# A change to a kernel

A Trainium2 kernel in Tile for eight cores. Each change is traced through the code before it is run; then its result is given, and at the end why.

## The inputs

From the reference program:

~~~python
kernel_name = 'mk_sandwich_d1_jaxref_r8_1c8e9f'
_drawn_inputs = setup_float32
def setup_float32(seed: int=0):
    np.random.seed(seed)
    _w = jnp.asarray
    def _L0_attn_setup():
        import jax, jax.numpy as jnp
        import numpy as np
        import math
        D_MODEL = 256
        N_HEADS = 16
        D_HEAD = 128
        BATCH = 2
        SEQ = 256
        key = jax.random.key(0)
        ks = jax.random.split(key, 5)
        std = 0.02
        x = jax.random.normal(ks[0], (BATCH, SEQ, D_MODEL), dtype=jnp.float32)
        W_Q = std * jax.random.normal(ks[1], (N_HEADS, D_HEAD, D_MODEL), dtype=jnp.float32)
        W_K = std * jax.random.normal(ks[2], (N_HEADS, D_HEAD, D_MODEL), dtype=jnp.float32)
        W_V = std * jax.random.normal(ks[3], (N_HEADS, D_HEAD, D_MODEL), dtype=jnp.float32)
        W_O = std * jax.random.normal(ks[4], (N_HEADS, D_MODEL, D_HEAD), dtype=jnp.float32)
        return {'x': x, 'W_Q': W_Q, 'W_K': W_K, 'W_V': W_V, 'W_O': W_O}
    _L0_attn_in = _L0_attn_setup()
    def _L0_ffn_setup():
        import jax, jax.numpy as jnp
        import numpy as np
        TOP_K = 8
        key = jax.random.key(0)
        k1, k2, k3 = jax.random.split(key, 3)
        B, S, H, E = (4, 512, 256, 64)
        hidden_states = jax.random.normal(k1, (B, S, H), dtype=jnp.float32)
        router_weight = jax.random.normal(k2, (E, H), dtype=jnp.float32)
        router_bias = jnp.zeros((E,), dtype=jnp.float32)
        expert_bias = jax.random.normal(k3, (E, H), dtype=jnp.float32) * 0.1
        return {'hidden_states': hidden_states, 'router_weight': router_weight, 'router_bias': router_bias, 'expert_bias': expert_bias}
    _L0_ffn_in = _L0_ffn_setup()
    _d = {'L0_attn_x': _L0_attn_in['x'], 'L0_attn_W_Q': _L0_attn_in['W_Q'], 'L0_attn_W_K': _L0_attn_in['W_K'], 'L0_attn_W_V': _L0_attn_in['W_V'], 'L0_attn_W_O': _L0_attn_in['W_O'], 'L0_ffn_router_weight': _L0_ffn_in['router_weight'], 'L0_ffn_router_bias': _L0_ffn_in['router_bias'], 'L0_ffn_expert_bias': _L0_ffn_in['expert_bias']}
    _x0 = _d['L0_attn_x']
    _d['L0_attn_x'] = jax.random.normal(jax.random.fold_in(jax.random.key(0), 1), (4, 256, 256), dtype=_x0.dtype)
    del _x0
    return _d
def setup_float32(seed=0):
    import zlib
    import numpy as np
    out = dict(_drawn_inputs(seed))
    spreads = {'L0_ffn_router_bias': (0.0, 0.1)}
    factors = {}
    for name, (base, spread) in spreads.items():
        noise = np.random.default_rng([zlib.crc32(name.encode()), seed]).standard_normal(out[name].shape)
        drawn = base * np.exp(spread * noise) if base else spread * noise
        out[name] = jnp.asarray(drawn.astype(out[name].dtype))
    for name, factor in factors.items():
        out[name] = (out[name] * factor).astype(out[name].dtype)
    return out
def setup_inputs():
    return {k: jnp.asarray(v).astype(jnp.bfloat16) for k, v in setup_float32(0).items()}
~~~

## The kernel

This version passes the check below.

~~~python
import math
import concourse.bass as bass
from concourse import mybir
from concourse.bass import Dst, RemoteDMATransfer
from concourse.kernels.custom_comms.operand import get_peer_info
from concourse.libnrt import ArmIdentity
from concourse.masks import make_identity
FP32 = mybir.dt.float32
BF16 = mybir.dt.bfloat16
ACT = mybir.ActivationFunctionType
ALU = mybir.AluOpType
AX = mybir.AxisListType
EPS = 1e-5
N_ARMS = 128
def input_shard_spec():
    return {
        "L0_attn_x": ("core_a", None, None),
        "L0_attn_W_Q": (("core_b", "hbm"), None, None),
        "L0_attn_W_K": (("core_b", "hbm"), None, None),
        "L0_attn_W_V": (("core_b", "hbm"), None, None),
        "L0_attn_W_O": (("core_b", "hbm"), None, None),
    }
def peers_of(arm):
    base = arm.logical - arm.logical % 8
    by_logical = {}
    for k in range(N_ARMS):
        a = ArmIdentity(k, n=N_ARMS)
        by_logical[a.logical] = a
    return [get_peer_info(arm.pa, by_logical[base + r].pa) for r in range(8)]
def split_mask(masks, per):
    free = 0xFFFF
    out = [0] * len(masks)
    for i in sorted(range(len(masks)), key=lambda i: bin(masks[i]).count("1")):
        got = 0
        for e in range(16):
            if got < per and (free & masks[i]) >> e & 1:
                out[i] |= 1 << e
                free &= ~(1 << e)
                got += 1
        assert got == per
    return out
def kernel(tc, ins, outs):
    nc = tc.nc
    x, out = ins["L0_attn_x"], outs[0]
    wq, wk, wv, wo = (ins["L0_attn_W_" + n] for n in "QKVO")
    wr, rb, eb = ins["L0_ffn_router_weight"], ins["L0_ffn_router_bias"], ins["L0_ffn_expert_bias"]
    H, T, scale = 4, 4, 1.0 / math.sqrt(128.0)
    E_ = mybir.EngineType
    with (
        tc.sbuf_pool(name="cst", bufs=1) as cst,
        tc.sbuf_pool(name="wrk", bufs=4) as wrk,
        tc.sbuf_pool(name="sml", bufs=6) as sml,
        tc.psum_pool(name="ps", bufs=2) as ps,
        tc.manual_schedule(engines={E_.PE, E_.Activation, E_.DVE, E_.Pool, E_.SP}),
    ):
        xr = cst.tile([128, T, 256], BF16, name="xr")
        xf = x.rearrange("b s d -> (b s) d")
        xl = xf.rearrange("(t p) d -> p t d", p=128)
        qk_nat = [cst.tile([128, 2, 2, 256], BF16, name="qk_nat%d" % i) for i in range(2)]
        v_nat = cst.tile([128, H, 256], BF16, name="v_nat")
        o_nat = cst.tile([128, H, 2, 128], BF16, name="o_nat")
        wr_sb = cst.tile([64, 256], BF16, name="wr_sb")
        eb_sb = cst.tile([64, 256], BF16, name="eb_sb")
        rb_sb = cst.tile([128, 64], BF16, name="rb_sb")
        xo = cst.tile([128, 256], BF16, name="xo")
        def load_qk(eng, i, n, w):
            eng.dma_start(out=qk_nat[i][:, n], in_=w[2 * i:2 * i + 2].rearrange("h e d -> e h d"))
        nc.sync.dma_start(out=xr[:, 0:2], in_=xl[:, 0:2])
        load_qk(nc.scalar, 0, 0, wq)
        nc.sync.dma_start(out=xr[:, 2:4], in_=xl[:, 2:4])
        load_qk(nc.scalar, 0, 1, wk)
        load_qk(nc.sync, 1, 0, wq)
        load_qk(nc.sync, 1, 1, wk)
        nc.scalar.preload_act_table_set("natural_log_exp_and_others")
        nc.sync.dma_start(out=v_nat[:], in_=wv.rearrange("h e d -> e h d"))
        nc.sync.dma_start(out=o_nat[:], in_=wo.rearrange("h (p j) e -> p h j e", j=2))
        nc.sync.dma_start(out=wr_sb[:], in_=wr[:, :])
        nc.sync.dma_start(out=eb_sb[:], in_=eb[:, :])
        nc.sync.dma_start(out=rb_sb[:], in_=rb[:].unsqueeze(0).to_broadcast([128, 64]))
        pid = nc.sync.partition_id()
        xv = xf.rearrange("(t q r) d -> q t r d", q=4, r=32)
        nc.sync.dma_start(
            out=xo[:], in_=xv[bass.ds(pid % 4, 1)].rearrange("q t r d -> (q t) r d"))
        epst = cst.tile([128, 1], FP32, name="epst")
        nc.vector.memset(epst[:], EPS)
        ident = cst.tile([128, 128], BF16, name="ident")
        make_identity(nc, ident[:])
        mask = cst.tile([128, 256], FP32, name="mask")
        nc.gpsimd.memset(mask[:], 0.0)
        nc.gpsimd.affine_select(
            out=mask[:, 128:256], in_=mask[:, 128:256], compare_op=ALU.is_ge, fill=-1e9,
            base=0, pattern=[[-1, 128]], channel_multiplier=1)
        identf = cst.tile([128, 128], FP32, name="identf")
        nc.gpsimd.tensor_copy(identf[:], ident[:])
        recv = cst.tile([128, 4, 256], BF16, name="recv")
        fin = [cst.tile([128, 4, 256], BF16, name="fin%d" % a) for a in range(2)]
        for a in range(2):
            nc.gpsimd.memset(fin[a][:], 0.0)
        with tc.collective(
            replica_groups=[list(range(8))], shared_outs=[recv[:], fin[0][:], fin[1][:]], sems=4
        ) as cc:
            sem_b = [cc.sems[0], cc.sems[1]]
            sem_f = [cc.sems[2], cc.sems[3]]
            def mm():
                return ps.tile([128, 512], FP32, name="mm", tag="mm", bufs=2)
            def mmb(tag="mm"):
                return ps.tile([128, 1024], BF16, name="mmb", tag=tag, bufs=2 if tag == "mm" else 1)
            xT = [cst.tile([128, 2, 256], BF16, name="xT%d" % b) for b in range(2)]
            xn = cst.tile([128, T, 256], BF16, name="xn")
            mv = [cst.tile([128, 2, 2], FP32, name="mv%d" % b) for b in range(2)]
            rstd = [cst.tile([128, 2], FP32, name="rstd%d" % b) for b in range(2)]
            def ln_stats(i):
                st = sml.tile([128, 6], FP32, name="st")
                nc.vector.bn_stats(st[:], xr[:, i])
                nc.vector.bn_aggr(mv[i // 2][:, i % 2], st[:])
            def ln_rstd(b):
                lnv = sml.tile([128, 2], FP32, name="lnv")
                nc.scalar.activation(lnv[:], mv[b][:, :, 1], ACT.Ln, bias=epst[:])
                nc.scalar.activation(rstd[b][:], lnv[:], ACT.Exp, scale=-0.5)
            def ln_apply(b):
                for t in range(2):
                    nc.vector.tensor_scalar(
                        xn[:, 2 * b + t], xr[:, 2 * b + t], mv[b][:, t, 0:1], rstd[b][:, t:t + 1],
                        op0=ALU.subtract, op1=ALU.mult)
            def ln_transpose(b):
                p = mmb()
                pv = p[:, 0:512].rearrange("p (c t s) -> p c t s", c=2, t=2)
                for t in range(2):
                    for c in range(2):
                        nc.tensor.transpose(
                            pv[:, c, t], xn[:, 2 * b + t, c * 128:(c + 1) * 128], ident[:])
                nc.vector.tensor_copy(xT[b].rearrange("p c s -> p (c s)"), p[:, 0:512])
            qkT = [cst.tile([128, 2, 2, 2, 128], BF16, name="qkT%d" % i) for i in range(2)]
            vT = cst.tile([128, 2, H, 128], BF16, name="vT")
            oT = cst.tile([128, H, 128, 2], BF16, name="oT")
            def qk_transpose(i):
                p = mmb("po" if i else "mm")
                pv = p.rearrange("p (n h c e) -> p n h c e", n=2, h=2, c=2)
                for n in range(2):
                    if i == 0:
                        warm_up(6)
                    for h in range(2):
                        for c in range(2):
                            nc.tensor.transpose(
                                pv[:, n, h, c], qk_nat[i][:, n, h, c * 128:(c + 1) * 128], ident[:])
                (nc.vector.tensor_copy if i else nc.scalar.copy)(
                    qkT[i].rearrange("p n h c e -> p (n h c e)"), p[:])
            def v_transpose():
                p = mmb()
                pv = p.rearrange("p (c h e) -> p c h e", c=2, h=H)
                for h in range(H):
                    for c in range(2):
                        nc.tensor.transpose(
                            pv[:, c, h], v_nat[:, h, c * 128:(c + 1) * 128], ident[:])
                nc.vector.tensor_copy(vT.rearrange("p c h e -> p (c h e)"), p[:])
            def o_transpose():
                p = mmb("po")
                pv = p.rearrange("p (h j d) -> p h j d", h=H, j=2)
                for h in range(H):
                    for j in range(2):
                        nc.tensor.transpose(pv[:, h, j], o_nat[:, h, j], ident[:])
                nc.scalar.copy(oT[:], pv.rearrange("p h j d -> p h d j"))
            U = 2 * H
            qk = {}
            vt = {}
            pS = {}
            Pn = {}
            PT = {}
            pTp = {}
            zT = {}
            po = {}
            stage = [[cst.tile([128, 256], BF16, name="stage%d%d" % (b, t)) for t in range(2)]
                     for b in range(2)]
            def st_qk(u):
                b, h = divmod(u, H)
                p = mm()
                for n in range(2):
                    for c in range(2):
                        nc.tensor.matmul(
                            p[:, n * 256:(n + 1) * 256], qkT[h // 2][:, n, h % 2, c], xT[b][:, c],
                            start=c == 0, stop=c == 1)
                qk[u] = wrk.tile([128, 512], BF16, name="qk")
                (nc.vector.tensor_copy if u == 1 else nc.scalar.copy)(qk[u][:], p[:])
            def st_v(t):
                p = mm()
                for c in range(2):
                    nc.tensor.matmul(
                        p[:], xT[t // 2][:, c, t % 2 * 128:(t % 2 + 1) * 128],
                        vT[:, c].rearrange("p h e -> p (h e)"), start=c == 0, stop=c == 1)
                vt[t] = cst.tile([128, 512], BF16, name="v%d" % t)
                nc.vector.tensor_copy(vt[t][:], p[:])
            def st_s(u):
                p = ps.tile([128, 384], FP32, name="pS", tag="pS")
                q, k = qk[u][:, 0:256], qk[u][:, 256:512]
                nc.tensor.matmul(p[:, 0:128], q[:, 0:128], k[:, 0:128], start=True, stop=True)
                nc.tensor.matmul(p[:, 128:384], q[:, 128:256], k, start=True, stop=True)
                nm = sml.tile([128, 2], FP32, name="nm")
                nc.vector.tensor_tensor_reduce(
                    p[:, 0:128], p[:, 0:128], mask[:, 128:256], -scale, 3e38,
                    op0=ALU.add, op1=ALU.min, accum_out=nm[:, 0:1])
                nc.vector.tensor_tensor_reduce(
                    p[:, 128:384], p[:, 128:384], mask[:], -scale, 3e38,
                    op0=ALU.add, op1=ALU.min, accum_out=nm[:, 1:2])
                pS[u] = (p, nm)
            def st_exp(u):
                p, nm = pS[u]
                P = wrk.tile([128, 384], BF16, name="P")
                sm = sml.tile([128, 2], FP32, name="sm")
                nc.scalar.activation(
                    P[:, 0:128], p[:, 0:128], ACT.Exp, bias=nm[:, 0:1], scale=-1.0,
                    accum_out=sm[:, 0:1])
                nc.scalar.activation(
                    P[:, 128:384], p[:, 128:384], ACT.Exp, bias=nm[:, 1:2], scale=-1.0,
                    accum_out=sm[:, 1:2])
                Pn[u] = (P, sm, sml.tile([128, 2], FP32, name="rs"),
                         wrk.tile([128, 384], BF16, name="Pn"))
            def st_norm(u):
                P, sm, rs, pn = Pn[u]
                nc.vector.reciprocal(rs[:], sm[:])
                nc.vector.tensor_scalar(pn[:, 0:128], P[:, 0:128], rs[:, 0:1], None, op0=ALU.mult)
                nc.vector.tensor_scalar(
                    pn[:, 128:384], P[:, 128:384], rs[:, 1:2], None, op0=ALU.mult)
            def st_pt(u):
                pn = Pn[u][3]
                p = ps.tile([128, 384], BF16, name="pT", tag="pT", bufs=2)
                for i in range(3):
                    nc.tensor.transpose(
                        p[:, i * 128:(i + 1) * 128], pn[:, i * 128:(i + 1) * 128], ident[:])
                pTp[u] = p
            def st_pt_out(u):
                PT[u] = wrk.tile([128, 384], BF16, name="PT")
                nc.vector.tensor_copy(PT[u][:], pTp[u][:])
            def st_pv(u):
                b, h = divmod(u, H)
                p = ps.tile([128, 256], FP32, name="pz", tag="pz", bufs=1)
                nc.tensor.matmul(
                    p[:], vt[2 * b][:, h * 128:(h + 1) * 128], PT[u][:, 0:256],
                    start=True, stop=False)
                nc.tensor.matmul(
                    p[:, 128:256], vt[2 * b + 1][:, h * 128:(h + 1) * 128], PT[u][:, 256:384],
                    start=False, stop=True)
                zT[u] = wrk.tile([128, 256], BF16, name="zT")
                nc.scalar.copy(zT[u][:], p[:])
            def st_o(u):
                b, h = divmod(u, H)
                if h == 0:
                    po[b] = ps.tile([128, 2, 256], FP32, name="po", tag="po", bufs=1)
                for t in range(2):
                    nc.tensor.matmul(
                        po[b][:, t], zT[u][:, t * 128:(t + 1) * 128],
                        oT[:, h].rearrange("p d j -> p (d j)"),
                        start=h == 0 and t == 0, stop=h == H - 1, skip_group_check=True)
                if h == H - 1:
                    nc.scalar.copy(stage[b][0][:], po[b][:, 0])
                    nc.vector.tensor_copy(stage[b][1][:], po[b][:, 1])
            def send(b):
                for arm in tc.SwitchCoreId([E_.Pool], n=N_ARMS):
                    pe = peers_of(arm)
                    rank = arm.logical % 8
                    g, hg = rank // 4 * 4, rank % 4
                    masks = split_mask([pe[g + r].peer_dma_mask for r in range(4) for _ in range(2)], 2)
                    xs = []
                    for r in range(4):
                        for t in range(2):
                            p0 = 32 * (2 * b + t)
                            xs.append(RemoteDMATransfer(
                                dma_engine_mask=masks[r * 2 + t],
                                src=stage[b][t][32 * r:32 * r + 32],
                                dst=Dst(recv[p0:p0 + 32, hg], rid=pe[g + r].peer_routing_id,
                                        pnc=pe[g + r].peer_pid, write_sem=sem_b[b].sem)))
                    cc.remote_dma_fused(xs)
            def moments(src, rows, name):
                s6 = sml.tile([rows, 6], FP32, name="s6" + name)
                nc.vector.bn_stats(s6[:], src)
                m2 = cst.tile([rows, 2], FP32, name="m2" + name)
                nc.vector.bn_aggr(m2[:], s6[:])
                return m2
            wrc = cst.tile([64, 256], FP32, name="wrc")
            ebc = cst.tile([64, 256], BF16, name="ebc")
            xoc = cst.tile([128, 256], FP32, name="xoc")
            wrT = cst.tile([128, 2, 64], FP32, name="wrT")
            xoT = cst.tile([128, 2, 128], FP32, name="xoT")
            raw_xo = cst.tile([128, 64], FP32, name="raw_xo")
            def centre(dst, src, rows, name):
                m2 = moments(src[:], rows, name)
                nc.gpsimd.tensor_scalar(dst[:], src[:], m2[:, 0:1], None, op0=ALU.subtract)
                return m2
            def prep_t():
                p = mm()
                for c in range(2):
                    nc.tensor.transpose(
                        p[:, c * 64:(c + 1) * 64], wrc[:, c * 128:(c + 1) * 128],
                        identf[0:64, 0:64])
                nc.scalar.copy(wrT.rearrange("p c e -> p (c e)"), p[:, 0:128])
                p = mmb()
                for c in range(2):
                    nc.tensor.transpose(
                        p[:, c * 128:(c + 1) * 128], xo[:, c * 128:(c + 1) * 128], ident[:])
                nc.scalar.copy(xoT.rearrange("p c e -> p (c e)"), p[:, 0:256])
            def prep_raw():
                p = mm()
                for c in range(2):
                    nc.tensor.matmul(
                        p[:, 0:64], xoT[:, c], wrT[:, c], start=c == 0, stop=c == 1)
                nc.scalar.copy(raw_xo[:], p[:, 0:64])
            warm = ps.tile([128, 128], FP32, name="warm", tag="pz", bufs=1)
            def warm_up(n):
                for _ in range(n):
                    nc.tensor.matmul(warm[:], ident[:], ident[:], start=True, stop=True)
            warm_up(16)
            ln_stats(0)
            ln_stats(1)
            ln_rstd(0)
            ln_stats(2)
            qk_transpose(0)
            ln_apply(0)
            warm_up(4)
            ln_transpose(0)
            ln_stats(3)
            ln_rstd(1)
            ln_apply(1)
            qk_transpose(1)
            st_qk(0)
            ln_transpose(1)
            st_qk(1)
            m2w = {}
            st_s(0)
            for k in range(U + 5):
                if k + 1 < U:
                    st_s(k + 1)
                if 0 <= k - 3 < U:
                    st_pv(k - 3)
                if k < U:
                    st_exp(k)
                if k + 2 < U:
                    st_qk(k + 2)
                if 0 <= k - 1 < U:
                    st_norm(k - 1)
                if 0 <= k - 2 < U:
                    st_pt_out(k - 2)
                if 0 <= k - 4 < U:
                    st_o(k - 4)
                if 0 <= k - 1 < U:
                    st_pt(k - 1)
                if k == 0:
                    v_transpose()
                if k == 1:
                    st_v(0)
                    st_v(1)
                    centre(wrc, wr_sb, 64, "w")
                if k == 2:
                    o_transpose()
                    centre(ebc, eb_sb, 64, "e")
                if k == 3:
                    mxo = centre(xoc, xo, 128, "x")
                if k == 4:
                    prep_t()
                    st_v(2)
                if k == 5:
                    prep_raw()
                    st_v(3)
                if k == H + 3:
                    send(0)
            send(1)
            for b in range(2):
                cc.wait_inc(sem_b[b], 16, acquire=[recv[:]])
            pa = mm()[:, 0:256]
            for r in range(4):
                nc.tensor.matmul(pa, ident[:], recv[:, r], start=r == 0, stop=r == 3)
            paT = ps.tile([128, 384], FP32, name="paT", tag="pS")
            for c in range(2):
                for r in range(4):
                    nc.tensor.matmul(
                        paT[:, c * 128:(c + 1) * 128], recv[:, r, c * 128:(c + 1) * 128], ident[:],
                        start=r == 0, stop=r == 3)
            def tiny(name):
                return sml.tile([128, 1], FP32, name=name)
            def rsqrt(v, name, bias, scale=1.0):
                l1 = tiny("l" + name)
                nc.scalar.activation(l1[:], v, ACT.Ln, bias=bias, scale=scale)
                r1 = tiny("r" + name)
                nc.scalar.activation(r1[:], l1[:], ACT.Exp, scale=-0.5)
                return r1
            ma = moments(pa, 128, "a")
            paTs = cst.tile([128, 256], FP32, name="paTs")
            nc.scalar.copy(paTs[:], paT[:, 0:256])
            r = rsqrt(ma[:, 1:2], "a", epst[:])
            junk = cst.tile([128, 256], FP32, name="junk")
            cov2 = tiny("cov2")
            nc.vector.tensor_tensor_reduce(
                junk[:], pa, xoc[:], 2.0 / 256, 0.0, op0=ALU.mult, op1=ALU.add, accum_out=cov2[:])
            v1a, v1 = tiny("v1a"), tiny("v1")
            nc.vector.tensor_scalar(
                v1a[:], ma[:, 1:2], r[:], cov2[:], op0=ALU.mult, op1=ALU.add)
            nc.vector.tensor_scalar(v1[:], v1a[:], r[:], mxo[:, 1:2], op0=ALU.mult, op1=ALU.add)
            r1 = rsqrt(v1[:], "b", epst[:])
            raw = ps.tile([128, 384], FP32, name="raw", tag="pS")
            for c in range(2):
                nc.tensor.matmul(
                    raw[:, 0:64], paTs[:, c * 128:(c + 1) * 128], wrT[:, c],
                    start=c == 0, stop=c == 1)
            A = cst.tile([128, 256], FP32, name="A")
            nc.vector.scalar_tensor_tensor(
                A[:], pa, r[:], xo[:], op0=ALU.mult, op1=ALU.add)
            c1 = tiny("c1")
            nc.vector.tensor_scalar(
                c1[:], ma[:, 0:1], r[:], mxo[:, 0:1], op0=ALU.mult, op1=ALU.add)
            L1 = cst.tile([128, 64], FP32, name="L1")
            nc.vector.scalar_tensor_tensor(
                L1[:], raw[:, 0:64], r[:], raw_xo[:], op0=ALU.mult, op1=ALU.add)
            Xn = cst.tile([128, 256], BF16, name="Xn")
            nc.scalar.activation(Xn[:], A[:], ACT.Identity, bias=c1[:], scale=-1.0)
            L = cst.tile([128, 64], FP32, name="L")
            nc.vector.scalar_tensor_tensor(
                L[:], L1[:], r1[:], rb_sb[:], op0=ALU.mult, op1=ALU.add)
            top = cst.tile([128, 8], FP32, name="top")
            nc.vector.max(top[:], L[:])
            nmx = tiny("nmx")
            nc.vector.tensor_scalar(nmx[:], top[:, 0:1], -1.0, None, op0=ALU.mult)
            e = cst.tile([128, 64], FP32, name="e")
            Z = tiny("Z")
            nc.scalar.activation(e[:], L[:], ACT.Exp, bias=nmx[:], accum_out=Z[:])
            R = cst.tile([128, 64], FP32, name="R")
            nc.vector.match_replace(R[:], top[:], L[:], -3e38)
            em = cst.tile([128, 64], BF16, name="em")
            sw = tiny("sw")
            nc.vector.scalar_tensor_tensor(
                em[:], R[:], -2.9e38, e[:], op0=ALU.is_le, op1=ALU.mult, accum_out=sw[:])
            sn = tiny("sn")
            nc.vector.tensor_scalar(sn[:], sw[:], r1[:], -1.0, op0=ALU.mult, op1=ALU.mult)
            dg = cst.tile([128, 128], BF16, name="dg")
            nc.vector.tensor_scalar(dg[:], ident[:], sn[:], None, op0=ALU.mult)
            pwT = ps.tile([64, 128], BF16, name="pwT", tag="pT", bufs=2)
            nc.tensor.transpose(pwT[:], em[:], ident[:])
            emT = cst.tile([64, 128], BF16, name="emT")
            nc.scalar.copy(emT[:], pwT[:])
            pf = mm()[:, 0:256]
            nc.tensor.matmul(pf, dg[:], Xn[:], start=True, stop=False)
            nc.tensor.matmul(pf, emT[:], ebc[:], start=False, stop=True)
            z2 = tiny("z2")
            nc.vector.tensor_scalar(z2[:], Z[:], Z[:], EPS, op0=ALU.mult, op1=ALU.mult)
            mr = tiny("mr")
            nc.vector.tensor_mul(mr[:], ma[:, 0:1], r[:])
            B = cst.tile([128, 256], FP32, name="B")
            nc.vector.tensor_scalar(B[:], A[:], mr[:], None, op0=ALU.subtract)
            ss = tiny("ss")
            sq = cst.tile([128, 256], FP32, name="sq")
            nc.scalar.activation(sq[:], pf, ACT.Square, accum_out=ss[:])
            rf = rsqrt(ss[:], "f", z2[:], 1.0 / 256)
            y = cst.tile([128, 256], BF16, name="y")
            nc.vector.scalar_tensor_tensor(
                y[:], pf, rf[:], B[:], op0=ALU.mult, op1=ALU.add)
            for arm in tc.SwitchCoreId([E_.Pool], n=N_ARMS):
                pe = peers_of(arm)
                rank = arm.logical % 8
                a, hg = rank // 4, rank % 4
                per = 4 if a == 0 else 2
                masks = split_mask([pe[0].peer_dma_mask] * 4, per)
                cc.remote_dma_fused([
                    RemoteDMATransfer(
                        dma_engine_mask=masks[t],
                        src=y[32 * t:32 * t + 32],
                        dst=Dst(fin[a][32 * hg:32 * hg + 32, t],
                                rid=pe[0].peer_routing_id, pnc=pe[0].peer_pid,
                                write_sem=sem_f[a].sem))
                    for t in range(4)])
                if rank == 0:
                    cc.wait_inc(sem_f[0], 4 * 16, acquire=[fin[0][:]])
                    cc.wait_inc(sem_f[1], 4 * 8, acquire=[fin[1][:]])
            ov = out.rearrange("b s d -> (b s) d").rearrange("(a n p) d -> a p n d", a=2, p=128)
            nc.sync.dma_start(out=ov[0], in_=fin[0][:])
            nc.scalar.dma_start(out=ov[1], in_=fin[1][:])
~~~

## The check

Each version is built for the chip and then run in the instruction-level simulator with its race detector on. The run must end, and the outputs must be finite and agree with the reference within bounds. A version can fail by a data race, a semaphore race, a deadlock, NaN or inf, wrong values, a read of memory that it has not written, or a refusal by the build. The simulator fills memory that was never written with NaN and refuses most reads of bytes that still belong to an earlier tile. Tile gives a tile its slot at its first write; tiles of one tag take their slots in the order in which the code first writes them, while other ready work may be reordered; a deadlock over slots is found when the kernel is built. The race detector takes semaphore waits and drains, with what follows from them, as order. Queue order serves between TensorE's matmuls and transposes, except in the row-tile case below; on another engine it does not order a compute instruction's write after an earlier compute instruction's read, whatever the distance. It also counts as data races, when nothing orders them, two engines on one PSUM bank and 32-partition quadrant, reads included; two matmuls from different row tiles of one tiling mode into one bank and quadrant; and two Pool instructions in which different Q7 cores both read or both write the same 16 partitions, the cores being counted from each operand's start partition. A wait on an engine's compute instruction covers its earlier compute instructions. Most reads of SBUF or PSUM bytes last written under another tensor's name are refused, padding included.

## Change 1, to the kernel above

~~~diff
--- before.py
+++ after.py
@@ -101,10 +101,11 @@
         ) as cc:
             sem_b = [cc.sems[0], cc.sems[1]]
             sem_f = [cc.sems[2], cc.sems[3]]
-            def mm():
-                return ps.tile([128, 512], FP32, name="mm", tag="mm", bufs=2)
-            def mmb(tag="mm"):
-                return ps.tile([128, 1024], BF16, name="mmb", tag=tag, bufs=2 if tag == "mm" else 1)
+            BUFS = {"mm": 2, "pS": 2, "pT": 2, "pz": 1, "po": 1}
+            def bank(tag="mm", dt=FP32):
+                return ps.tile(
+                    [128, 512 if dt == FP32 else 1024], dt, name="bank_" + tag, tag=tag,
+                    bufs=BUFS[tag])
             xT = [cst.tile([128, 2, 256], BF16, name="xT%d" % b) for b in range(2)]
             xn = cst.tile([128, T, 256], BF16, name="xn")
             mv = [cst.tile([128, 2, 2], FP32, name="mv%d" % b) for b in range(2)]
@@ -123,7 +124,7 @@
                         xn[:, 2 * b + t], xr[:, 2 * b + t], mv[b][:, t, 0:1], rstd[b][:, t:t + 1],
                         op0=ALU.subtract, op1=ALU.mult)
             def ln_transpose(b):
-                p = mmb()
+                p = bank("pT" if b else "mm", BF16)
                 pv = p[:, 0:512].rearrange("p (c t s) -> p c t s", c=2, t=2)
                 for t in range(2):
                     for c in range(2):
@@ -134,7 +135,7 @@
             vT = cst.tile([128, 2, H, 128], BF16, name="vT")
             oT = cst.tile([128, H, 128, 2], BF16, name="oT")
             def qk_transpose(i):
-                p = mmb("po" if i else "mm")
+                p = bank("po" if i else "mm", BF16)
                 pv = p.rearrange("p (n h c e) -> p n h c e", n=2, h=2, c=2)
                 for n in range(2):
                     if i == 0:
@@ -146,15 +147,15 @@
                 (nc.vector.tensor_copy if i else nc.scalar.copy)(
                     qkT[i].rearrange("p n h c e -> p (n h c e)"), p[:])
             def v_transpose():
-                p = mmb()
+                p = bank("pT", BF16)
                 pv = p.rearrange("p (c h e) -> p c h e", c=2, h=H)
                 for h in range(H):
                     for c in range(2):
                         nc.tensor.transpose(
                             pv[:, c, h], v_nat[:, h, c * 128:(c + 1) * 128], ident[:])
-                nc.vector.tensor_copy(vT.rearrange("p c h e -> p (c h e)"), p[:])
+                nc.scalar.copy(vT.rearrange("p c h e -> p (c h e)"), p[:])
             def o_transpose():
-                p = mmb("po")
+                p = bank("po", BF16)
                 pv = p.rearrange("p (h j d) -> p h j d", h=H, j=2)
                 for h in range(H):
                     for j in range(2):
@@ -164,6 +165,7 @@
             qk = {}
             vt = {}
             pS = {}
+            sc = {}
             Pn = {}
             PT = {}
             pTp = {}
@@ -173,16 +175,16 @@
                      for b in range(2)]
             def st_qk(u):
                 b, h = divmod(u, H)
-                p = mm()
+                p = bank()
                 for n in range(2):
                     for c in range(2):
                         nc.tensor.matmul(
                             p[:, n * 256:(n + 1) * 256], qkT[h // 2][:, n, h % 2, c], xT[b][:, c],
                             start=c == 0, stop=c == 1)
                 qk[u] = wrk.tile([128, 512], BF16, name="qk")
-                (nc.vector.tensor_copy if u == 1 else nc.scalar.copy)(qk[u][:], p[:])
+                nc.scalar.copy(qk[u][:], p[:])
             def st_v(t):
-                p = mm()
+                p = bank()
                 for c in range(2):
                     nc.tensor.matmul(
                         p[:], xT[t // 2][:, c, t % 2 * 128:(t % 2 + 1) * 128],
@@ -190,69 +192,77 @@
                 vt[t] = cst.tile([128, 512], BF16, name="v%d" % t)
                 nc.vector.tensor_copy(vt[t][:], p[:])
             def st_s(u):
-                p = ps.tile([128, 384], FP32, name="pS", tag="pS")
+                p = bank("pS")
                 q, k = qk[u][:, 0:256], qk[u][:, 256:512]
                 nc.tensor.matmul(p[:, 0:128], q[:, 0:128], k[:, 0:128], start=True, stop=True)
                 nc.tensor.matmul(p[:, 128:384], q[:, 128:256], k, start=True, stop=True)
-                nm = sml.tile([128, 2], FP32, name="nm")
-                nc.vector.tensor_tensor_reduce(
-                    p[:, 0:128], p[:, 0:128], mask[:, 128:256], -scale, 3e38,
-                    op0=ALU.add, op1=ALU.min, accum_out=nm[:, 0:1])
-                nc.vector.tensor_tensor_reduce(
-                    p[:, 128:384], p[:, 128:384], mask[:], -scale, 3e38,
-                    op0=ALU.add, op1=ALU.min, accum_out=nm[:, 1:2])
-                pS[u] = (p, nm)
+                pS[u] = p
+            def st_max(u):
+                p = pS[u]
+                sc[u] = []
+                for i, (a, n) in enumerate(((0, 128), (128, 256))):
+                    S = wrk.tile([128, n], FP32, name="S%d" % i)
+                    nm = sml.tile([128, 1], FP32, name="nm%d" % i)
+                    nc.vector.tensor_tensor_reduce(
+                        S[:], p[:, a:a + n], mask[:, 256 - n:256], -scale, 3e38,
+                        op0=ALU.add, op1=ALU.min, accum_out=nm[:])
+                    sc[u].append((S, nm))
             def st_exp(u):
-                p, nm = pS[u]
-                P = wrk.tile([128, 384], BF16, name="P")
-                sm = sml.tile([128, 2], FP32, name="sm")
-                nc.scalar.activation(
-                    P[:, 0:128], p[:, 0:128], ACT.Exp, bias=nm[:, 0:1], scale=-1.0,
-                    accum_out=sm[:, 0:1])
-                nc.scalar.activation(
-                    P[:, 128:384], p[:, 128:384], ACT.Exp, bias=nm[:, 1:2], scale=-1.0,
-                    accum_out=sm[:, 1:2])
-                Pn[u] = (P, sm, sml.tile([128, 2], FP32, name="rs"),
-                         wrk.tile([128, 384], BF16, name="Pn"))
+                P = []
+                for i, n in ((0, 128), (1, 256)):
+                    S, nm = sc[u][i]
+                    Pi = wrk.tile([128, n], BF16, name="P%d" % i)
+                    sm = sml.tile([128, 1], FP32, name="sm%d" % i)
+                    nc.scalar.activation(
+                        Pi[:], S[:], ACT.Exp, bias=nm[:], scale=-1.0, accum_out=sm[:])
+                    P.append((Pi, sm))
+                Pn[u] = P
             def st_norm(u):
-                P, sm, rs, pn = Pn[u]
-                nc.vector.reciprocal(rs[:], sm[:])
-                nc.vector.tensor_scalar(pn[:, 0:128], P[:, 0:128], rs[:, 0:1], None, op0=ALU.mult)
-                nc.vector.tensor_scalar(
-                    pn[:, 128:384], P[:, 128:384], rs[:, 1:2], None, op0=ALU.mult)
+                out_ = []
+                rs = []
+                for i in range(2):
+                    rs.append(sml.tile([128, 1], FP32, name="rs%d" % i))
+                    nc.vector.reciprocal(rs[i][:], Pn[u][i][1][:])
+                for i, n in ((0, 128), (1, 256)):
+                    pn = wrk.tile([128, n], BF16, name="pn%d" % i)
+                    nc.vector.tensor_scalar(
+                        pn[:], Pn[u][i][0][:], rs[i][:], None, op0=ALU.mult)
+                    out_.append(pn)
+                Pn[u] = out_
             def st_pt(u):
-                pn = Pn[u][3]
-                p = ps.tile([128, 384], BF16, name="pT", tag="pT", bufs=2)
+                p = bank("pT", BF16)
                 for i in range(3):
-                    nc.tensor.transpose(
-                        p[:, i * 128:(i + 1) * 128], pn[:, i * 128:(i + 1) * 128], ident[:])
+                    src = Pn[u][1][:, (i - 1) * 128:i * 128] if i else Pn[u][0][:]
+                    nc.tensor.transpose(p[:, i * 128:(i + 1) * 128], src, ident[:])
                 pTp[u] = p
             def st_pt_out(u):
                 PT[u] = wrk.tile([128, 384], BF16, name="PT")
-                nc.vector.tensor_copy(PT[u][:], pTp[u][:])
+                nc.vector.tensor_copy(PT[u][:], pTp[u][:, 0:384])
             def st_pv(u):
                 b, h = divmod(u, H)
-                p = ps.tile([128, 256], FP32, name="pz", tag="pz", bufs=1)
+                p = bank("pz")[:, 0:256]
                 nc.tensor.matmul(
-                    p[:], vt[2 * b][:, h * 128:(h + 1) * 128], PT[u][:, 0:256],
+                    p, vt[2 * b][:, h * 128:(h + 1) * 128], PT[u][:, 0:256],
                     start=True, stop=False)
                 nc.tensor.matmul(
                     p[:, 128:256], vt[2 * b + 1][:, h * 128:(h + 1) * 128], PT[u][:, 256:384],
                     start=False, stop=True)
                 zT[u] = wrk.tile([128, 256], BF16, name="zT")
-                nc.scalar.copy(zT[u][:], p[:])
+                nc.scalar.copy(zT[u][:], p)
             def st_o(u):
                 b, h = divmod(u, H)
                 if h == 0:
-                    po[b] = ps.tile([128, 2, 256], FP32, name="po", tag="po", bufs=1)
+                    p = bank("po")
+                    po[b] = [p[:, 0:256], bank()[:, 0:256] if b else p[:, 256:512]]
                 for t in range(2):
                     nc.tensor.matmul(
-                        po[b][:, t], zT[u][:, t * 128:(t + 1) * 128],
+                        po[b][t], zT[u][:, t * 128:(t + 1) * 128],
                         oT[:, h].rearrange("p d j -> p (d j)"),
-                        start=h == 0 and t == 0, stop=h == H - 1, skip_group_check=True)
+                        start=h == 0 and (b == 1 or t == 0), stop=h == H - 1,
+                        skip_group_check=True)
                 if h == H - 1:
-                    nc.scalar.copy(stage[b][0][:], po[b][:, 0])
-                    nc.vector.tensor_copy(stage[b][1][:], po[b][:, 1])
+                    nc.scalar.copy(stage[b][0][:], po[b][0])
+                    nc.vector.tensor_copy(stage[b][1][:], po[b][1])
             def send(b):
                 for arm in tc.SwitchCoreId([E_.Pool], n=N_ARMS):
                     pe = peers_of(arm)
@@ -286,27 +296,27 @@
                 nc.gpsimd.tensor_scalar(dst[:], src[:], m2[:, 0:1], None, op0=ALU.subtract)
                 return m2
             def prep_t():
-                p = mm()
+                p = bank()
                 for c in range(2):
                     nc.tensor.transpose(
                         p[:, c * 64:(c + 1) * 64], wrc[:, c * 128:(c + 1) * 128],
                         identf[0:64, 0:64])
                 nc.scalar.copy(wrT.rearrange("p c e -> p (c e)"), p[:, 0:128])
-                p = mmb()
+                p = bank(dt=BF16)
                 for c in range(2):
                     nc.tensor.transpose(
                         p[:, c * 128:(c + 1) * 128], xo[:, c * 128:(c + 1) * 128], ident[:])
                 nc.scalar.copy(xoT.rearrange("p c e -> p (c e)"), p[:, 0:256])
             def prep_raw():
-                p = mm()
+                p = bank()
                 for c in range(2):
                     nc.tensor.matmul(
                         p[:, 0:64], xoT[:, c], wrT[:, c], start=c == 0, stop=c == 1)
                 nc.scalar.copy(raw_xo[:], p[:, 0:64])
-            warm = ps.tile([128, 128], FP32, name="warm", tag="pz", bufs=1)
             def warm_up(n):
+                warm = bank("pz")[:, 0:128]
                 for _ in range(n):
-                    nc.tensor.matmul(warm[:], ident[:], ident[:], start=True, stop=True)
+                    nc.tensor.matmul(warm, ident[:], ident[:], start=True, stop=True)
             warm_up(16)
             ln_stats(0)
             ln_stats(1)
@@ -314,16 +324,16 @@
             ln_stats(2)
             qk_transpose(0)
             ln_apply(0)
+            ln_stats(3)
+            ln_rstd(1)
             warm_up(4)
             ln_transpose(0)
-            ln_stats(3)
-            ln_rstd(1)
             ln_apply(1)
             qk_transpose(1)
             st_qk(0)
+            st_qk(1)
             ln_transpose(1)
-            st_qk(1)
-            m2w = {}
+            v_transpose()
             st_s(0)
             for k in range(U + 5):
                 if k + 1 < U:
@@ -331,6 +341,7 @@
                 if 0 <= k - 3 < U:
                     st_pv(k - 3)
                 if k < U:
+                    st_max(k)
                     st_exp(k)
                 if k + 2 < U:
                     st_qk(k + 2)
@@ -343,31 +354,35 @@
                 if 0 <= k - 1 < U:
                     st_pt(k - 1)
                 if k == 0:
-                    v_transpose()
+                    st_v(0)
+                    centre(wrc, wr_sb, 64, "w")
                 if k == 1:
-                    st_v(0)
                     st_v(1)
-                    centre(wrc, wr_sb, 64, "w")
                 if k == 2:
                     o_transpose()
                     centre(ebc, eb_sb, 64, "e")
                 if k == 3:
                     mxo = centre(xoc, xo, 128, "x")
+                    vxe = cst.tile([128, 1], FP32, name="vxe")
+                    nc.gpsimd.tensor_scalar(vxe[:], mxo[:, 1:2], EPS, None, op0=ALU.add)
                 if k == 4:
-                    prep_t()
                     st_v(2)
                 if k == 5:
+                    st_v(3)
+                if k == U:
+                    prep_t()
+                if k == U + 1:
                     prep_raw()
-                    st_v(3)
                 if k == H + 3:
                     send(0)
             send(1)
+            warm_up(14)
             for b in range(2):
                 cc.wait_inc(sem_b[b], 16, acquire=[recv[:]])
-            pa = mm()[:, 0:256]
+            pa = bank()[:, 0:256]
             for r in range(4):
                 nc.tensor.matmul(pa, ident[:], recv[:, r], start=r == 0, stop=r == 3)
-            paT = ps.tile([128, 384], FP32, name="paT", tag="pS")
+            paT = bank("pS")
             for c in range(2):
                 for r in range(4):
                     nc.tensor.matmul(
@@ -382,19 +397,18 @@
                 nc.scalar.activation(r1[:], l1[:], ACT.Exp, scale=-0.5)
                 return r1
             ma = moments(pa, 128, "a")
-            paTs = cst.tile([128, 256], FP32, name="paTs")
-            nc.scalar.copy(paTs[:], paT[:, 0:256])
             r = rsqrt(ma[:, 1:2], "a", epst[:])
             junk = cst.tile([128, 256], FP32, name="junk")
             cov2 = tiny("cov2")
             nc.vector.tensor_tensor_reduce(
                 junk[:], pa, xoc[:], 2.0 / 256, 0.0, op0=ALU.mult, op1=ALU.add, accum_out=cov2[:])
-            v1a, v1 = tiny("v1a"), tiny("v1")
+            v1a = tiny("v1a")
             nc.vector.tensor_scalar(
                 v1a[:], ma[:, 1:2], r[:], cov2[:], op0=ALU.mult, op1=ALU.add)
-            nc.vector.tensor_scalar(v1[:], v1a[:], r[:], mxo[:, 1:2], op0=ALU.mult, op1=ALU.add)
-            r1 = rsqrt(v1[:], "b", epst[:])
-            raw = ps.tile([128, 384], FP32, name="raw", tag="pS")
+            paTs = cst.tile([128, 256], FP32, name="paTs")
+            nc.scalar.copy(paTs[:], paT[:, 0:256])
+            r1 = rsqrt(v1a[:], "b", vxe[:], r[:])
+            raw = bank("pS")
             for c in range(2):
                 nc.tensor.matmul(
                     raw[:, 0:64], paTs[:, c * 128:(c + 1) * 128], wrT[:, c],
@@ -430,11 +444,11 @@
             nc.vector.tensor_scalar(sn[:], sw[:], r1[:], -1.0, op0=ALU.mult, op1=ALU.mult)
             dg = cst.tile([128, 128], BF16, name="dg")
             nc.vector.tensor_scalar(dg[:], ident[:], sn[:], None, op0=ALU.mult)
-            pwT = ps.tile([64, 128], BF16, name="pwT", tag="pT", bufs=2)
-            nc.tensor.transpose(pwT[:], em[:], ident[:])
+            pwT = bank("pT", BF16)[0:64, 0:128]
+            nc.tensor.transpose(pwT, em[:], ident[:])
             emT = cst.tile([64, 128], BF16, name="emT")
-            nc.scalar.copy(emT[:], pwT[:])
-            pf = mm()[:, 0:256]
+            nc.scalar.copy(emT[:], pwT)
+            pf = bank()[:, 0:256]
             nc.tensor.matmul(pf, dg[:], Xn[:], start=True, stop=False)
             nc.tensor.matmul(pf, emT[:], ebc[:], start=False, stop=True)
             z2 = tiny("z2")
~~~

### Trace

1. Hunks in order.
- `bank()` replaces `mm`/`mmb`; its tags are mm 2, pS 2, pT 2, pz 1, po 1.
- `ln_transpose(1)` and `v_transpose` move to tag pT, and the latter's copy moves to ScalarE. `qk_transpose` and `o_transpose` keep their tags.
- `st_qk(1)`'s copy goes to ScalarE.
- `st_s` loses its reduces. `st_max` writes SBUF tiles S0/S1 and nm0/nm1; `st_exp`, `st_norm` and `st_pt` use split tiles P0/P1, sm, rs, pn0/pn1.
- `st_pv` takes a slice of a pz bank.
- `st_o` puts po[1]'s second half in an mm bank and alters `start`.
- `warm_up` takes a new pz tile per call, and a call of 14 is added after `send(1)`.
- The prologue is reordered; `v_transpose`, `st_v`, `centre`, `prep_t` and `prep_raw` move.
- `vxe` is new on Pool. `v1` goes, and `rsqrt` gets `vxe` as bias and `r` as scale.
- `paT`, `raw`, `pwT` and `pf` come from `bank`.

2. PSUM space. Each bank is [128, 512] FP32 or [128, 1024] BF16, 2 KiB per partition either way. 2+2+2+1+1 = 8 banks, which is exactly PSUM. No other PSUM tile remains, since the old `warm` allocation is removed.

3. Does `warm_up` with a fresh pz tile stall? Calls of 16, 6, 6 and 4 write four successive tiles of a one-slot tag. Only TensorE accesses them, so each is released by matmuls earlier in the same queue. `st_pv(0)` follows at k=3. The last `warm_up(14)` needs the slot of pz(7), read by `nc.scalar.copy(zT[u][:], p)`; `st_o(7)` already depends on that copy and precedes it on TensorE. Nothing reads `warm`.

4. Prologue order. mm takes qk_transpose(0), ln_transpose(0), st_qk(0), st_qk(1). The third needs the first released by the ScalarE copy into `qkT[0]`, which is queued earlier; the fourth needs the `xT[0]` copy, also earlier. `st_qk(1)` has b=0 and h=1, so it reads `qkT[0]` and `xT[0]`, both written. `xT[1]` is first read by `st_qk(4)` at k=2, after `ln_transpose(1)`. `ln_rstd(1)` reads `mv[1]`, whose halves come from `ln_stats(2)` and `ln_stats(3)`, both earlier in code. `ln_apply(1)` stays after it.

5. pT rotation. ln_transpose(1) and v_transpose fill both slots; their copies on VectorE and ScalarE are queued before the loop. `st_pt(0)` at k=1 reuses one. At a middle trip, k=5, `st_pt(4)` needs pT(2) free, and `st_pt_out(2)` ran at k=4. `st_pt_out` reads 0:384 and the three transposes write 0:384. `v_transpose` copies all 1024 columns, and 2·4·128 = 1024 are written. ln_transpose copies 0:512, all written.

6. pS rotation. st_s(0) and st_s(1) fill both slots. At k=1 st_s(2) needs pS(0) free, and `st_max(0)` ran at k=0. At k=6 st_s(7) needs pS(5), read by `st_max(5)` at k=5. The last release is `st_max(7)` at k=7; paT and raw come later. Could TensorE wait on something behind itself? st_max needs only scores already issued, so no cycle forms.

7. Is the softmax the same? `mask[:, 256 - n:256]` gives 128:256 for n=128 and 0:256 for n=256, as before. S = -scale·(score+mask), nm is its minimum, and exp(-S + nm) subtracts the maximum. The reduce has one PSUM input, one SBUF input and an SBUF FP32 output. The Trainium skill limits a VectorE instruction to one PSUM tensor input, and this keeps to it. `st_pt` for i=0 takes pn0; for i=1 and 2 it takes pn1 columns 0:128 and 128:256, which matches the old layout. `st_norm` reads `Pn[u][i]` fully before `Pn[u] = out_`.

8. SBUF slots. wrk holds per slot 1024+512+1024+256+512+256+512+768+512 = 5376 bytes, times four about 21 KiB; growth is far from the limit. Names differ per index, and the list-built `mv%d` tiles that coexist in a bufs=1 pool show that a name has its own slots. Every wrk tile lives at most about one trip beyond its writer, against four slots.

9. `st_o`. For b=0, `start` holds only for h=0, t=0: its clear covers the whole bank, so t=1 overwrites with bits clear and later heads accumulate. For b=1 the halves lie in different banks, so each needs its own start; `h == 0 and (b == 1 or t == 0)` gives both. Each is read at columns 0:256, all written. With b=0 ScalarE and VectorE read one bank, but it is one tile, whose same-bank accesses are serialized.

10. Is there a deadlock over mm? At k=8 st_o(4) first writes the po bank, then an mm bank X, held until the stage copies at k=11. In the same trip `prep_t` asks for two mm banks, and k=9 asks for one. `st_qk` ended at k=5 (u=7) and `st_v(3)` at k=5, so the other bank Y is free by then. prep_t's first tile takes Y. Its second must take Y again, after `nc.scalar.copy(wrT...)`, which needs only earlier TensorE work.

If slots rotated strictly, the second would want X, released only after st_o(7), which sits behind it on TensorE: a cycle. Slots are, however, drawn from a pool of free ones at first write, so Y is given. prep_raw takes Y at k=9 after the xoT copy. `pa` comes after all of these.

11. po tag. o_transpose at k=2 is released by the `oT` copy on ScalarE, and st_o(0) is at k=4. po[0] is released by the stage copies at k=7, and st_o(4) is at k=8. The order holds.

12. Moved readers. st_v(0) at k=0 reads `vT`, written before the loop. st_pv(0) at k=3 reads vt[0] and vt[1], written at k=0 and k=1. st_pv(4) at k=7 reads vt[2] and vt[3], from k=4 and k=5. prep_t at k=8 reads `wrc` (k=0) and `xo` (DMA). prep_raw at k=9 reads wrT and xoT. `raw_xo` is read only in the tail.

13. `vxe`: Pool reads `mxo[:, 1:2]`, an SBUF FP32 column written by bn_aggr, and writes a fresh cst tile. Its neighbours on Pool are the xoc subtraction and later the send. All operands start at partition 0, so each core keeps its own 16 partitions. VectorE's write of m2x is a tracked dependency.

14. Tail. Ln(r·v1a + vxe) equals Ln(v1 + EPS) of the old code, because v1 = v1a·r + var(xo). `scale=r[:]` is a [128,1] pointer, which the Trainium skill allows for ACTIVATE. `r` is written by ScalarE and read by ScalarE two instructions later; the skill warns of stale same-engine scalars, and the tracked dependency supplies the wait. `v1` has no remaining reader. The removed `m2w` was never used.

15. `pwT` is [0:64, 0:128] of a pT bank, fully written by the transpose of `em` and fully read. `raw` takes the pS bank beside paT. `pf` takes the mm bank other than pa's, or any free one.

16. Weighing: no race or value change was found. The riskiest new access is po[1]'s second half held in an mm bank across prep_t; it closes because `if k == U: prep_t()` comes after the last st_qk and st_v, leaving one bank to recycle from the free pool. The remaining doubt is a build-time slot deadlock if allocation were strictly rotating. The forecast is a pass.

Verdict before the run: it passes the check (chance of passing: 84 in 100).

### Result

The version passed the check.

## Why change 1 passed

A near version deadlocked:

~~~text
concourse.bass_interp.DeadlockException: Deadlock detected!
Tile bank_pz_406 (needed by I-407, InstMatmult from kernel.py::240) is waiting for a slot of tag 'pz' of pool 'ps' (bufs=1); all of that tag's slots are held by bank_pz_175.
If the tiles on a line above must be live at the same time, raise bufs= for their tag or give some of them another tag.
Core 0, ins I-408, InstMatmult from kernel.py::243 deadlocked waiting for instruction I-407, InstMatmult from kernel.py::240 to start in instruction I-408
Core 0, ins I-410, InstTensorCopy from kernel.py::247 deadlocked waiting for instruction I-407, InstMatmult from kernel.py::240 to complete in instruction I-410
[cut]
~~~

From that version to this one:

~~~diff
--- before.py
+++ after.py
@@ -220,8 +220,12 @@
             def st_norm(u):
                 out_ = []
+                rs = []
+                for i in range(2):
+                    rs.append(sml.tile([128, 1], FP32, name="rs%d" % i))
+                    nc.vector.reciprocal(rs[i][:], Pn[u][i][1][:])
                 for i, n in ((0, 128), (1, 256)):
-                    Pi, sm = Pn[u][i]
                     pn = wrk.tile([128, n], BF16, name="pn%d" % i)
-                    nc.vector.tensor_scalar(pn[:], Pi[:], sm[:], None, op0=ALU.divide)
+                    nc.vector.tensor_scalar(
+                        pn[:], Pn[u][i][0][:], rs[i][:], None, op0=ALU.mult)
                     out_.append(pn)
                 Pn[u] = out_
@@ -310,6 +314,6 @@
                         p[:, 0:64], xoT[:, c], wrT[:, c], start=c == 0, stop=c == 1)
                 nc.scalar.copy(raw_xo[:], p[:, 0:64])
-            warm = bank("pz")[:, 0:128]
             def warm_up(n):
+                warm = bank("pz")[:, 0:128]
                 for _ in range(n):
                     nc.tensor.matmul(warm, ident[:], ident[:], start=True, stop=True)
~~~

The place most easily broken is tag `pz`, which has one slot (`"pz": 1`), shared by `warm_up` and `st_pv`. This change adds `warm_up(14)` after `send(1)`. The line that keeps it right is `warm = bank("pz")[:, 0:128]` inside `warm_up`: each call's tile is last used by that call's own matmuls. The slot is therefore free for `st_pv(0)` at k=3, and `warm_up(14)` takes a fresh tile after the last `zT` copy.

The near version made that tile once, before `def warm_up(n)`. Its last use was then `warm_up(14)`, behind every `st_pv`, so the first `st_pv` tile could not get the slot. The message says so: `bank_pz_406`, needed by I-407, waits for tag 'pz' (bufs=1), held by `bank_pz_175`. Counted from the hunk header `@@ -220,8`, line 240 of the near version is the first matmul of `st_pv`, and the only `pz` tile written before the first `st_pv` is the warm tile. The rule comes from the message and the code: a slot stays held until its tile's last access.

The older passing kernel also had one warm tile. It was protected because all of its `warm_up` calls precede the first `st_pv`. The divide-to-reciprocal hunk touches no PSUM slot, so the deadlock does not depend on it.

On a chip. No chip run of this version is shown, and a pass in the simulator leaves that open.

The trace in hindsight. The forecast was right. Step 3 decided it: it asked whether a fresh `pz` tile per call stalls, and closed it with four prologue calls (16, 6, 6, 4) and the `zT` copy that precedes `warm_up(14)`. The near version's deadlock is on that same tag. Step 16 ranked po[1]'s second half in an mm bank as the riskiest access, whereas the near version's run shows `pz` failing. The pass settles the doubt left in steps 10 and 16: while one mm bank is held from `st_o(4)` to the stage copies, `prep_t` and `prep_raw` do get the other one repeatedly. Step 10 rested on slots coming from a free pool, and the build bears that out here.

To carry over. When a change adds a late use of a helper that writes a PSUM tile, check whether the tile is made once or per call, and whether another tile of a one-slot tag must be written between its first and last use.
